# Moving the xdt and bw evacuations of the Mamba scan from ScalarE to VectorE, with the PE, ScalarE and VectorE trip orders rearranged to match

A Trainium2 kernel in raw Bass, reviewed for correctness before it was run.

## The reference

~~~python
import numpy as np
import jax
import jax.numpy as jnp
def _softmax(x, axis=-1):
    return jax.nn.softmax(x, axis=axis)
def _gelu(x):
    return jax.nn.gelu(x, approximate=True)
def _silu(x):
    return jax.nn.silu(x)
def _sigmoid(x):
    return jax.nn.sigmoid(x)
def _layernorm(x, axis=-1, eps=1e-05):
    m = jnp.mean(x, axis=axis, keepdims=True)
    v = jnp.var(x, axis=axis, keepdims=True)
    return (x - m) / jnp.sqrt(v + eps)
def _scatter_add(tgt, idx, src, axis=0):
    return tgt.at[idx].add(src)
def _segment_sum(src, seg, n):
    return jax.ops.segment_sum(src, seg, n)
kernel_name = 'mk_prb_d1_jaxref_r8_249ffe'
def setup_inputs(seed: int=0):
    np.random.seed(seed)
    _w = jnp.asarray
    def _L0_attn_setup():
        import jax, jax.numpy as jnp
        import numpy as np
        D_MODEL = 128
        D_STATE = 64
        D_CONV = 4
        EXPAND = 2
        HEADDIM = 128
        NGROUPS = 1
        D_INNER = EXPAND * D_MODEL
        NHEADS = D_INNER // HEADDIM
        CONV_DIM = D_INNER + 2 * NGROUPS * D_STATE
        D_IN_PROJ = 2 * D_INNER + 2 * NGROUPS * D_STATE + NHEADS
        BATCH, SEQLEN = (2, 256)
        DT_MIN, DT_MAX, DT_FLOOR = (0.001, 0.1, 0.0001)
        RMS_EPS = 1e-05
        def _mamba2_forward(u, in_proj_w, conv_w, conv_b, dt_bias, A_log, D_param, norm_w, out_proj_w):
            B, L, _ = u.shape
            zxbcdt = jnp.einsum('bld,ed->ble', u, in_proj_w)
            z = zxbcdt[..., :D_INNER]
            xBC = zxbcdt[..., D_INNER:D_INNER + CONV_DIM]
            dt = jax.nn.softplus(zxbcdt[..., D_INNER + CONV_DIM:] + dt_bias)
            xc = jnp.swapaxes(xBC, 1, 2)
            xc = jax.lax.conv_general_dilated(xc, conv_w, window_strides=(1,), padding=[(D_CONV - 1, 0)], feature_group_count=CONV_DIM)
            xc = jax.nn.silu(xc + conv_b[None, :, None])
            xBC = jnp.swapaxes(xc, 1, 2)
            x = xBC[..., :D_INNER].reshape(B, L, NHEADS, HEADDIM)
            Bmat = xBC[..., D_INNER:D_INNER + D_STATE]
            Cmat = xBC[..., D_INNER + D_STATE:]
            A = -jnp.exp(A_log)
            def step(state, inp):
                dt_t, x_t, B_t, C_t = inp
                dA = jnp.exp(dt_t * A)[:, :, None, None]
                state = state * dA + dt_t[:, :, None, None] * x_t[:, :, :, None] * B_t[:, None, None, :]
                y_t = jnp.einsum('bhpn,bn->bhp', state, C_t) + D_param[None, :, None] * x_t
                return (state, y_t)
            state0 = jnp.zeros((B, NHEADS, HEADDIM, D_STATE), u.dtype)
            inputs = (jnp.moveaxis(dt, 1, 0), jnp.moveaxis(x, 1, 0), jnp.moveaxis(Bmat, 1, 0), jnp.moveaxis(Cmat, 1, 0))
            _, ys = jax.lax.scan(step, state0, inputs)
            y = jnp.moveaxis(ys, 0, 1).reshape(B, L, D_INNER)
            yg = y * jax.nn.silu(z)
            rms = jax.lax.rsqrt(jnp.mean(yg * yg, axis=-1, keepdims=True) + RMS_EPS)
            yn = yg * rms * norm_w
            return jnp.einsum('ble,de->bld', yn, out_proj_w)
        key = jax.random.key(seed)
        ks = jax.random.split(key, 8)
        u = jax.random.normal(ks[0], (BATCH, SEQLEN, D_MODEL), jnp.float32)
        in_proj_w = jax.random.normal(ks[1], (D_IN_PROJ, D_MODEL), jnp.float32) * 0.02
        conv_w = jax.random.normal(ks[2], (CONV_DIM, 1, D_CONV), jnp.float32) * 0.2
        conv_b = jax.random.normal(ks[3], (CONV_DIM,), jnp.float32) * 0.02
        dt = jnp.exp(jax.random.uniform(ks[4], (NHEADS,)) * (jnp.log(DT_MAX) - jnp.log(DT_MIN)) + jnp.log(DT_MIN))
        dt = jnp.maximum(dt, DT_FLOOR)
        dt_bias = dt + jnp.log(-jnp.expm1(-dt))
        A_log = jnp.log(jax.random.uniform(ks[5], (NHEADS,), minval=1.0, maxval=16.0))
        D_param = jnp.ones((NHEADS,), jnp.float32)
        norm_w = jnp.ones((D_INNER,), jnp.float32)
        out_proj_w = jax.random.normal(ks[6], (D_MODEL, D_INNER), jnp.float32) * 0.02
        return {'u': u, 'in_proj_w': in_proj_w, 'conv_w': conv_w, 'conv_b': conv_b, 'dt_bias': dt_bias, 'A_log': A_log, 'D_param': D_param, 'norm_w': norm_w, 'out_proj_w': out_proj_w}
    _L0_attn_in = _L0_attn_setup()
    def _L0_ffn_setup():
        import jax, jax.numpy as jnp
        import numpy as np
        N_EMBED = 128
        HIDDEN = int(2 / 3 * 4 * N_EMBED)
        NUM_EXPERTS = 8
        TOP_K = 2
        key = jax.random.key(seed)
        ks = jax.random.split(key, 5)
        B, T, C, E, H = (2, 256, N_EMBED, NUM_EXPERTS, HIDDEN)
        s = 0.02
        return {'x': jax.random.normal(ks[0], (B, T, C), dtype=jnp.float32), 'gate_w': jax.random.normal(ks[1], (E, C), dtype=jnp.float32) * s, 'w1': jax.random.normal(ks[2], (E, H, C), dtype=jnp.float32) * s, 'w2': jax.random.normal(ks[3], (E, H, C), dtype=jnp.float32) * s, 'w3': jax.random.normal(ks[4], (E, C, H), dtype=jnp.float32) * s}
    _L0_ffn_in = _L0_ffn_setup()
    _d = {'L0_attn_u': _L0_attn_in['u'], 'L0_attn_in_proj_w': _L0_attn_in['in_proj_w'], 'L0_attn_conv_w': _L0_attn_in['conv_w'], 'L0_attn_conv_b': _L0_attn_in['conv_b'], 'L0_attn_dt_bias': _L0_attn_in['dt_bias'], 'L0_attn_A_log': _L0_attn_in['A_log'], 'L0_attn_D_param': _L0_attn_in['D_param'], 'L0_attn_norm_w': _L0_attn_in['norm_w'], 'L0_attn_out_proj_w': _L0_attn_in['out_proj_w'], 'L0_ffn_gate_w': _L0_ffn_in['gate_w'], 'L0_ffn_w1': _L0_ffn_in['w1'], 'L0_ffn_w2': _L0_ffn_in['w2'], 'L0_ffn_w3': _L0_ffn_in['w3']}
    _x0 = _d['L0_attn_u']
    _d['L0_attn_u'] = jax.random.normal(jax.random.fold_in(jax.random.key(seed), 1), (2, 2048, 128), dtype=_x0.dtype)
    del _x0
    return _d
def reference(L0_attn_u, L0_attn_in_proj_w, L0_attn_conv_w, L0_attn_conv_b, L0_attn_dt_bias, L0_attn_A_log, L0_attn_D_param, L0_attn_norm_w, L0_attn_out_proj_w, L0_ffn_gate_w, L0_ffn_w1, L0_ffn_w2, L0_ffn_w3):
    def _L0_attn_ref(u, in_proj_w, conv_w, conv_b, dt_bias, A_log, D_param, norm_w, out_proj_w):
        import jax, jax.numpy as jnp
        import numpy as np
        D_MODEL = 128
        D_STATE = 64
        D_CONV = 4
        EXPAND = 2
        HEADDIM = 128
        NGROUPS = 1
        D_INNER = EXPAND * D_MODEL
        NHEADS = D_INNER // HEADDIM
        CONV_DIM = D_INNER + 2 * NGROUPS * D_STATE
        D_IN_PROJ = 2 * D_INNER + 2 * NGROUPS * D_STATE + NHEADS
        BATCH, SEQLEN = (2, 256)
        DT_MIN, DT_MAX, DT_FLOOR = (0.001, 0.1, 0.0001)
        RMS_EPS = 1e-05
        def _mamba2_forward(u, in_proj_w, conv_w, conv_b, dt_bias, A_log, D_param, norm_w, out_proj_w):
            B, L, _ = u.shape
            zxbcdt = jnp.einsum('bld,ed->ble', u, in_proj_w)
            z = zxbcdt[..., :D_INNER]
            xBC = zxbcdt[..., D_INNER:D_INNER + CONV_DIM]
            dt = jax.nn.softplus(zxbcdt[..., D_INNER + CONV_DIM:] + dt_bias)
            xc = jnp.swapaxes(xBC, 1, 2)
            xc = jax.lax.conv_general_dilated(xc, conv_w, window_strides=(1,), padding=[(D_CONV - 1, 0)], feature_group_count=CONV_DIM)
            xc = jax.nn.silu(xc + conv_b[None, :, None])
            xBC = jnp.swapaxes(xc, 1, 2)
            x = xBC[..., :D_INNER].reshape(B, L, NHEADS, HEADDIM)
            Bmat = xBC[..., D_INNER:D_INNER + D_STATE]
            Cmat = xBC[..., D_INNER + D_STATE:]
            A = -jnp.exp(A_log)
            def step(state, inp):
                dt_t, x_t, B_t, C_t = inp
                dA = jnp.exp(dt_t * A)[:, :, None, None]
                state = state * dA + dt_t[:, :, None, None] * x_t[:, :, :, None] * B_t[:, None, None, :]
                y_t = jnp.einsum('bhpn,bn->bhp', state, C_t) + D_param[None, :, None] * x_t
                return (state, y_t)
            state0 = jnp.zeros((B, NHEADS, HEADDIM, D_STATE), u.dtype)
            inputs = (jnp.moveaxis(dt, 1, 0), jnp.moveaxis(x, 1, 0), jnp.moveaxis(Bmat, 1, 0), jnp.moveaxis(Cmat, 1, 0))
            _, ys = jax.lax.scan(step, state0, inputs)
            y = jnp.moveaxis(ys, 0, 1).reshape(B, L, D_INNER)
            yg = y * jax.nn.silu(z)
            rms = jax.lax.rsqrt(jnp.mean(yg * yg, axis=-1, keepdims=True) + RMS_EPS)
            yn = yg * rms * norm_w
            return jnp.einsum('ble,de->bld', yn, out_proj_w)
        return _mamba2_forward(u, in_proj_w, conv_w, conv_b, dt_bias, A_log, D_param, norm_w, out_proj_w)
    def _L0_ffn_ref(x, gate_w, w1, w2, w3):
        import jax, jax.numpy as jnp
        import numpy as np
        N_EMBED = 128
        HIDDEN = int(2 / 3 * 4 * N_EMBED)
        NUM_EXPERTS = 8
        TOP_K = 2
        B, T, C = x.shape
        E = gate_w.shape[0]
        xt = x.reshape(-1, C)
        N = xt.shape[0]
        logits = jnp.einsum('nc,ec->ne', xt, gate_w)
        top_vals, top_idx = jax.lax.top_k(logits, TOP_K)
        top_w = jax.nn.softmax(top_vals.astype(jnp.float32), axis=-1).astype(x.dtype)
        route = jnp.zeros((N, E), dtype=x.dtype)
        route = route.at[jnp.arange(N)[:, None], top_idx].set(top_w)
        h1 = jnp.einsum('nc,ehc->enh', xt, w1)
        h2 = jnp.einsum('nc,ehc->enh', xt, w2)
        act = jax.nn.silu(h1) * h2
        expert_out = jnp.einsum('enh,ech->enc', act, w3)
        out = jnp.einsum('ne,enc->nc', route, expert_out)
        return out.reshape(B, T, C)
    x = L0_attn_u
    xn = _layernorm(x, axis=-1)
    x = x + _L0_attn_ref(xn, L0_attn_in_proj_w, L0_attn_conv_w, L0_attn_conv_b, L0_attn_dt_bias, L0_attn_A_log, L0_attn_D_param, L0_attn_norm_w, L0_attn_out_proj_w) + _L0_ffn_ref(xn, L0_ffn_gate_w, L0_ffn_w1, L0_ffn_w2, L0_ffn_w3)
    return x
_drawn_inputs = setup_inputs
def setup_inputs(seed=0):
    import zlib
    import numpy as np
    out = dict(_drawn_inputs(seed))
    spreads = {'L0_attn_D_param': (1.0, 0.6), 'L0_attn_norm_w': (1.0, 0.6)}
    factors = {'L0_attn_dt_bias': 8.0,
     'L0_attn_A_log': 8.0,
     'L0_ffn_gate_w': 8.0,
     'L0_ffn_w1': 8.0,
     'L0_ffn_w2': 8.0,
     'L0_ffn_w3': 8.0,
     'L0_attn_conv_b': 4.535}
    for name, (base, spread) in spreads.items():
        noise = np.random.default_rng([zlib.crc32(name.encode()), seed]).standard_normal(out[name].shape)
        drawn = base * np.exp(spread * noise) if base else spread * noise
        out[name] = jnp.asarray(drawn.astype(out[name].dtype))
    for name, factor in factors.items():
        out[name] = (out[name] * factor).astype(out[name].dtype)
    return out
~~~

## The kernel before

This version passed the check below.

Parts that the change does not touch are left out, as marked.

~~~python
from contextlib import ExitStack
import concourse.bass as bass
from concourse import mybir
F32 = mybir.dt.float32
U32 = mybir.dt.uint32
I32 = mybir.dt.int32
ALU = mybir.AluOpType
ACT = mybir.ActivationFunctionType
AX = mybir.AxisListType
P = 128
LN_EPS = 1e-5
RMS_EPS = 1e-5
DECAY_FLOOR = -104.0
TOP_K = 2
OOB = 65535
def rolled(eng, n, head, tail, unroll, body, done=0):
    first = -(-head // unroll)
    last = (n - tail) // unroll
    for s in range(done, first * unroll):
        body(s // unroll, s % unroll)
    with eng.Fori(first, last, 1) as g:
        for u in range(unroll):
            body(g, u)
    for s in range(last * unroll, n):
        body(s // unroll, s % unroll)
def fixed(i):
    return isinstance(i, int)
def from_(i, k):
    return not fixed(i) or i >= k
def before(i, n):
    return not fixed(i) or i < n
def build(nc, u, in_projT, conv_w, conv_b, dt_bias, A_log, D_param, norm_w, out_projT, gateT, w1T, w2T, w3T, out):
    BATCH, SEQ, D = u.shape
    N = BATCH * SEQ
    TILES = N // P
    Q = 4
    KC = Q // BATCH
    QUADS = TILES // Q
    E, HID = w1T.shape[1], w1T.shape[2]
    DI = norm_w.shape[0] * norm_w.shape[1]
    HEADS = dt_bias.shape[0]
    CONV = conv_b.shape[0] * conv_b.shape[1]
    TAPS = conv_w.shape[2]
    DS = (CONV - DI) // 2
    CT = CONV // P
    HALO = TAPS - 1
    W = Q * P
    SL_ = KC * P
    NL = E + HEADS
    HC = -(-HID // P)
    BLOCKS = (N * TOP_K) // P + E
    ROW = D + 2
    XD = 4
    LAG = 3
    R8 = 8
    assert D == P and HEADS == 2 and DI == HEADS * P and DS == 64 and BLOCKS % R8 == 0 and CT == 3
    with ExitStack() as ctx:
        def sb(name, shape, dt=F32):
            return ctx.enter_context(nc.sbuf_tensor(name, shape, dt))
        def sem(name):
            return ctx.enter_context(nc.semaphore(name))
        def sems(name, n):
            return [sem(f"{name}{k}") for k in range(n)]
        sorted_rows = nc.dram_tensor("sorted_rows", [BLOCKS * P, ROW], F32, kind="Internal").ap()
        slot_rows = nc.dram_tensor("slot_rows", [N * TOP_K, D], F32, kind="Internal").ap()
        ecum_rows = nc.dram_tensor("ecum_rows", [TILES * HEADS, P], F32, kind="Internal").ap()
# ... lines 67 to 87 left out
        EW = 2 * HID + HC * D
# ... lines 89 to 100 left out
        WORK = 24 * 1024 + 512
# ... lines 102 to 144 left out
        FILL = 8
        fill = carve([FILL, ROW])
        lg = carve([TILES, NL])
        V = [carve([TILES, E]) for _ in range(4)]
        VT = [carve([E, TILES]) for _ in range(5)]
# ... lines 150 to 174 left out
        bank = [ctx.enter_context(nc.psum_tensor(f"bank{k}", [P, 512], F32)) for k in range(8)]
# ... lines 176 to 199 left out
        r_exp = sem("dt_exp_ready")
        r_den = sem("series_divisor_ready")
        r_inv = sem("series_divisor_inverted")
        r_na = sem("exp_a_log_ready")
        r_a = sem("decays_ready")
        r_cum = sem("cumulated_ready")
        r_ecum = sem("ecum_ready")
        r_tot = sem("chunk_decays_ready")
        r_ecT = sem("ecum_transposed")
        r_ecS = sem("ecum_copied")
        r_ecD = sem("ecum_stored")
        r_wo = sem("w_out_ready")
        sc_in = sem("rows_scattered")
        p_pre, p_z, p_T, p_G, p_D, p_st, p_y, p_O = (
            sem(n) for n in ("conv_in_projected", "z_projected", "x_transposed", "bc_product", "decay_sums",
                             "state_added", "y_ready", "out_projected"))
        s_pre, s_z, s_xs, s_ed, s_sq = (sem(n) for n in ("pre_copied", "z_silued", "conv_silued", "decays_exped",
                                                         "squares_ready"))
        s_xdt, s_bw = sem("xdt_ready"), sem("bw_ready")
        v_halo, v_tap, v_conv, v_gT, v_mT, v_S, v_ye, v_yg, v_ms, v_out = (
            sem(n) for n in ("halo_copied", "tap_added", "conv_ready", "gT_ready", "mT_ready", "state_ready",
                             "y_skip_added", "y_gated", "mean_square_ready", "mamba_added"))
        g_sq = sem("squares_summed")
        g_rms, g_ce, g_aU = sem("rms_ready"), sem("ce_ready"), sem("aU_ready")
        e_in = sems("ecum_in", 2)
        c_in = sems("c_copied", 2)
        m_in = sems("block_in", R8)
        m_pad = sem("pad_zeroed")
        m_T, m_h1, m_h2, m_ta, m_o = (sem(n) for n in ("rows_transposed", "h1_ready", "h2_ready",
                                                       "act_transposed", "expert_out_ready"))
        m_xg, m_s, m_a, m_aT, m_yo = (sem(n) for n in ("rowsT_ready", "silu_ready", "act_ready", "actT_ready",
                                                       "expert_rows_ready"))
        m_out = sems("expert_rows_out", R8)
        y_in = sems("slots_in", QUADS)
        f_sum, f_res = sem("slots_summed"), sem("result_ready")
        o_out = sem("result_out")
        block = ctx.enter_context(nc.Block())
        def tiles_view(dram):
            return dram.rearrange("b (i k p) d -> i p b k d", k=KC, p=P)
        u_v, out_v = tiles_view(u), tiles_view(out)
        slots_v = slot_rows.rearrange("(b i k p s) d -> i p b k (s d)", b=BATCH, k=KC, p=P, s=TOP_K)
        ecum_v = ecum_rows.rearrange("(i m h) t -> i h m t", m=Q, h=HEADS)
        sorted_v = sorted_rows.rearrange("(n p) r -> n p r", p=P)
        DECAY_HEADS = [(1, bank[7]), (0, bank[4])]
        def quad(t, i):
            return t[:, bass.ds(Q * i, Q)]
        def take_over_b(eng):
            eng.wait_ge(a_row, TOP_K * QUADS)
            eng.wait_ge(f_out, 16 * BLOCKS // FILL)
# ... lines 249 to 251 left out
        def _(sp):
            def load_x(g, w):
# ... lines 254 to 259 left out
                if fixed(i) and i == 1:
                    sp.dma_start(w_small[:, 0:E], gateT).then_inc(wts_route, 16)
                    sp.dma_start(w_small[:, E:NL], in_projT[:, 2 * DI + 2 * DS:]).then_inc(wts_route, 16)
            def small_weights():
                sp.dma_start(b_dt[:, :], dt_bias.partition_broadcast(P)).then_inc(wts, 16)
# ... lines 265 to 287 left out
            def feed(g, w):
# ... lines 289 to 292 left out
                for h in range(HEADS):
                    sp.dma_start(ebc[w][DS * h:DS * h + DS],
                                 src[h].partition_broadcast(DS)).then_inc(e_in[w], 16)
                sp.wait_ge(s_xs, 3 * i + 3)
                if from_(i, 2):
                    sp.wait_ge(p_G, i - 1)
                for h in range(HEADS):
                    sp.dma_start(cd[w][DS * h:DS * h + DS, :], bcT[w][DS:2 * DS, :]).then_inc(c_in[w], 16)
            rolled(sp, QUADS, 2, 0, 2, feed)
            sp.wait_ge(sc_in, 16 * TOP_K * TILES)
            sp.wait_ge(v_conv, CT * QUADS)
            sp.wait_ge(s_xs, CT * QUADS)
            def load_block(g, w):
                if from_(g, 1):
# ... lines 307 to 317 left out
        def _(gp):
# ... lines 319 to 346 left out
            def ln(g, w):
# ... lines 348 to 351 left out
                gp.tensor_tensor(ve[w], mean_var[w][:, :, 1], eps_c[:, :], ALU.add).then_inc(a_ve, 1)
                gp.tensor_tensor(nmean[w], mean_var[w][:, :, 0], minus_c[:, :], ALU.mult).then_inc(a_ve, 1)
                gp.wait_ge(a_ve, 2 * i + 2)
                gp.tensor_tensor(rstd[w], ve[w], neg_half[:, :], ALU.pow).then_inc(a_rstd, 1)
                gp.wait_ge(a_rstd, i + 1)
                gp.tensor_tensor(nbias[w], nmean[w], rstd[w], ALU.mult).then_inc(a_nb, 1)
            gp.wait_ge(c_done, 11 + TOP_K * BATCH)
            rolled(gp, QUADS, XD, 0, XD, ln)
# ... lines 360 to 389 left out
            def make_aU(i):
                for h, _ in DECAY_HEADS:
                    if i >= 1:
                        gp.wait_ge(p_D, HEADS * i)
                    gp.tensor_tensor(aU[:, h, :].rearrange("p (m t) -> p m t", m=Q),
                                     upper[:, :].unsqueeze(1).to_broadcast([P, Q, P]),
                                     quad(a_all, i)[:, :, h].unsqueeze(2).to_broadcast([P, Q, P]),
                                     ALU.mult).then_inc(g_aU, 1)
            def make_ce(q):
                v = q % 2
                gp.wait_ge(c_in[v], 16 * HEADS * (q // 2 + 1))
                gp.wait_ge(e_in[v], 16 * HEADS * (q // 2 + 1))
                if q >= 1:
                    gp.wait_ge(p_y, KC * q)
                gp.tensor_tensor(ce, cd[v], ebc[v].rearrange("p m t -> p (m t)"), ALU.mult).then_inc(g_ce, 1)
            all_rows = [(s, r) for r in range(TILES) for s in range(TOP_K)]
            def scatter(n):
# ... lines 407 to 414 left out
            for i in range(1, QUADS + 2):
# ... lines 416 to 427 left out
                if i >= 2:
                    gp.wait_ge(v_ms, i - 1)
                    if i >= 4:
                        gp.wait_ge(v_out, i - 3)
                    gp.tensor_tensor(rms[i % 2], ms[i % 2], neg_half[:, :], ALU.pow).then_inc(g_rms, 1)
                if i > 1:
# ... lines 434 to 445 left out
        def _(act):
            def norm(g, w):
                i = XD * g + w
                if from_(i, 2):
                    act.wait_ge(a_tr, i - 1)
                    act.activation(xnT[:, bass.ds(W * (i - 2), W)], bank[(w - 2) % XD][:, :],
                                   ACT.Copy).then_inc(a_cpT, 1)
                if before(i, QUADS):
                    act.wait_ge(a_nb, i + 1)
# ... lines 455 to 461 left out
            def evac_pre(g, w, cs):
                i = 2 * g + w
                for c in cs:
                    act.wait_ge(p_pre, CT * i + c + 1)
                    if from_(i, 1):
                        act.wait_ge(v_halo, i)
                        act.wait_ge(s_xs, CT * (i - 1) + c + 1)
                    act.activation(pre[w][:, c, :, HALO:],
                                   bank[c % 2][:, :].rearrange("p (b t) -> p b t", b=BATCH), ACT.Copy)
                    act.activation(conv[:, c, :], bank[c % 2][:, :], ACT.Copy,
                                   scale=w_conv[:, c, TAPS - 1:TAPS]).then_inc(s_pre, 1)
            def silu_z(g, w):
                i = 2 * g + w
                for h in range(HEADS):
                    act.wait_ge(p_z, HEADS * i + h + 1)
                    if from_(i, 2):
                        act.wait_ge(v_yg, HEADS * (i - 1))
                    act.activation(zs[w][:, h, :], bank[1 - h][:, :], ACT.Silu).then_inc(s_z, 1)
            def silu_conv(g, w):
                i = 2 * g + w
                for c in range(CT):
                    act.wait_ge(v_conv, CT * i + c + 1)
                    if from_(i, 2):
                        act.wait_ge(p_T, CT * (i - 1))
                        act.wait_ge(p_G, i - 1)
                        act.wait_ge(v_yg, HEADS * (i - 1))
                        act.wait_ge(g_ce, i - 1)
                    act.activation(xT[w][:, c, :] if c < HEADS else bcT[w], conv[:, c, :], ACT.Silu,
                                   bias=b_conv[:, c:c + 1]).then_inc(s_xs, 1)
            act.wait_ge(wts, 128)
            for h in range(HEADS):
                f_ = act.activation(w_out[:, h, :], w_out[:, h, :], ACT.Copy, scale=w_norm[:, h:h + 1])
            f_.then_inc(r_wo, 1)
            act.activation(neg_a[:, :], a_log[:, :], ACT.Exp).then_inc(r_na, 1)
            act.wait_ge(r_abs, 1)
            act.activation(sp_[4], sp_[3], ACT.Exp, scale=-1.0).then_inc(r_exp, 1)
            evac_pre(0, 0, range(CT))
            act.wait_ge(r_d, 1)
            act.activation(ex_top, tn[2], ACT.Exp).then_inc(r_ex, 1)
            act.wait_ge(r_cum, 1)
            C2 = TILES * HEADS
            act.activation(ecum.rearrange("p r h -> p (r h)"), bank[3][:, 0:C2], ACT.Exp).then_inc(r_ecum, 1)
            act.activation(w_end[:, :, :].rearrange("p r h -> p (r h)"), bank[3][:, C2:2 * C2], ACT.Exp)
            for h in range(HEADS):
                t = act.activation(e_tot[DS * h:DS * h + DS, :],
                                   bank[3][DS * h:DS * h + DS, 2 * C2 + h:3 * C2:HEADS], ACT.Exp)
            t.then_inc(r_tot, 1)
            act.wait_ge(r_ecT, 1)
            act.activation(ecT[0:C2, :], bank[2][0:C2, 0:P], ACT.Copy).then_inc(r_ecS, 1)
            act.wait_ge(a_row, TOP_K * QUADS)
            act.wait_ge(a_lg, QUADS)
            silu_z(0, 0)
            silu_conv(0, 0)
            def scan(g, w):
                i = 2 * g + w
                q, r, v = i - 1, i - 2, 1 - w
                has_q = from_(i, 1) and before(i, QUADS + 1)
                has_i = before(i, QUADS)
                def decays(n):
                    h, src = DECAY_HEADS[n]
                    act.wait_ge(p_D, HEADS * q + n + 1)
                    if from_(i, 2):
                        act.wait_ge(v_mT, HEADS * (q - 1) + n + 1)
                    act.activation(ed[h], src[:, :], ACT.Exp).then_inc(s_ed, 1)
                if has_q:
                    decays(0)
                    for h in range(HEADS):
                        act.wait_ge(p_T, CT * q + h + 1)
                        if from_(i, 3):
                            act.wait_ge(p_y, KC * (q - 1))
                        for m in range(Q):
                            t = act.activation(xdt[v][:, m, h, :], bank[2 + h][:, P * m:P * m + P], ACT.Copy,
                                               scale=quad(dt_all, q)[:, m, h:h + 1])
                        t.then_inc(s_xdt, 1)
                if has_i:
                    evac_pre(g, w, (0,))
                if has_q:
                    decays(1)
                    act.wait_ge(p_T, CT * q + 3)
                    if from_(i, 2):
                        act.wait_ge(p_st, q)
                    else:
                        take_over_b(act)
                    for m in range(Q):
                        for h in range(HEADS):
                            t = act.activation(bw[:, m, h, :], bank[2][:, P * m:P * m + DS], ACT.Copy,
                                               scale=quad(w_end, q)[:, m, h:h + 1])
                    t.then_inc(s_bw, 1)
                if has_i:
                    evac_pre(g, w, (1,))
                if from_(i, 2):
                    for h in range(HEADS):
                        act.wait_ge(v_yg, HEADS * r + h + 1)
                        if from_(i, 3):
                            act.wait_ge(g_sq, r)
                        act.activation(sq[:, h, :], yg[:, h, :], ACT.Square).then_inc(s_sq, 1)
                if has_i:
                    evac_pre(g, w, (2,))
                    silu_z(g, w)
                    silu_conv(g, w)
            rolled(act, QUADS + 1, 4, 1, 2, scan, done=1)
            def evac_rows(i, w):
                v = w % 2
                act.wait_ge(m_T, i + 1)
                if from_(i, 2):
                    act.wait_ge(m_h2, i - 1)
                act.activation(xg[v], bank[2 + v][:, 0:P], ACT.Copy).then_inc(m_xg, 1)
            for w in range(2):
                evac_rows(w, w)
            scan(QUADS // 2, 1)
            def moe(g, w):
                j = R8 * g + w
                v = w % 2
                if before(j, BLOCKS):
                    act.wait_ge(m_h1, j + 1)
                    if from_(j, 2):
                        act.wait_ge(m_a, j - 1)
                    act.activation(s1[v][:, 0:HID], bank[v][:, 0:HID], ACT.Silu).then_inc(m_s, 1)
                if from_(j, 1) and before(j + 1, BLOCKS):
                    evac_rows(j + 1, w + 1)
                if from_(j, 2):
                    o = (w - 2) % R8
                    act.wait_ge(m_o, j - 1)
                    if from_(j, R8 + 2):
                        act.wait_ge(m_out[o], 16 * (g if w >= 2 else g - 1))
                    act.activation(yo[o], bank[4][:, 0:D], ACT.Copy).then_inc(m_yo, 1)
            rolled(act, BLOCKS + 2, R8 + 2, 3, R8, moe)
            for i in range(QUADS):
                act.wait_ge(f_res, i + 1)
                for b in range(BATCH):
                    act.dma_start(out_v[i][:, b], res[i][:, KC * b:KC * b + KC, :]).then_inc(o_out, 16)
            act.wait_ge(o_out, 16 * BATCH * QUADS)
        @block.vector
        def _(ve_):
# ... lines 596 to 607 left out
            def ln(g, w):
# ... lines 609 to 615 left out
                def copy_rows(s):
                    ve_.tensor_copy(quad(rows[:, s], i - LAG)[:, :, 0:D], xn[o]).then_inc(a_row, 1)
                if from_(i, LAG):
                    ve_.wait_ge(a_norm, i - LAG + 1)
# ... lines 620 to 641 left out
            def halo(g, w):
                i, v = 2 * g + w, 1 - w
                ve_.wait_ge(s_pre, CT * i)
                ve_.tensor_copy(pre[w][:, :, :, 0:HALO].rearrange("p s b t -> p (s b) t"),
                                pre[v][:, :, :, SL_:SL_ + HALO].rearrange("p s b t -> p (s b) t")
                                ).then_inc(v_halo, 1)
            def conv_taps(g, w, c):
                i = 2 * g + w
                if c == 0:
                    ve_.wait_ge(v_halo, i + 1)
                o = conv[:, c, :].rearrange("p (b t) -> p b t", b=BATCH)
                for k in range(HALO):
                    if k == 0:
                        ve_.wait_ge(s_pre, CT * i + c + 1)
                    else:
                        ve_.wait_ge(v_tap, (HALO - 1) * (CT * i + c) + k)
                    ve_.scalar_tensor_tensor(out=o, in0=pre[w][:, c, :, k:k + SL_], scalar=w_conv[:, c, k:k + 1],
                                             in1=o, op0=ALU.mult, op1=ALU.add
                                             ).then_inc(v_tap if k < HALO - 1 else v_conv, 1)
            for w in range(2):
                h0 = ve_.memset(pre[w][:, :, :, 0:HALO].rearrange("p s b t -> p (s b) t"), 0.0)
            h0.then_inc(v_halo, 1)
            ve_.wait_ge(c_done, 11 + TOP_K * BATCH)
            ve_.wait_ge(a_lg, QUADS)
# ... lines 666 to 715 left out
            def state_step(q, k):
                if k == 0:
                    ve_.wait_ge(p_st, q + 1)
                    if from_(q, 1):
                        ve_.wait_ge(p_y, KC * q)
                        ve_.wait_ge(v_S, KC * q)
                    else:
                        ve_.wait_ge(s_zero, 1)
                else:
                    ve_.wait_ge(p_y, KC * q + 1)
                    ve_.wait_ge(v_S, KC * q + 1)
                for b in range(BATCH):
                    m = KC * b + k
                    s = ve_.scalar_tensor_tensor(
                        out=state[b][1 - k][:, :], in0=state[b][k][:, :],
                        scalar=e_tot[:, bass.ds(Q * q + m, 1)], in1=bank[7][:, P * m:P * m + P],
                        op0=ALU.mult, op1=ALU.add)
                s.then_inc(v_S, 1)
            def gate(r, w):
                for h in range(HEADS):
                    ve_.wait_ge(p_y, KC * (r + 1))
                    if from_(r, 1):
                        ve_.wait_ge(p_O, r)
                        ve_.wait_ge(s_sq, HEADS * r)
                    ve_.scalar_tensor_tensor(out=yg[:, h, :], in0=xT[w][:, h, :], scalar=d_skip[:, h:h + 1],
                                             in1=bank[5 + h][:, :], op0=ALU.mult, op1=ALU.add).then_inc(v_ye, 1)
                for h in range(HEADS):
                    ve_.wait_ge(v_ye, HEADS * r + h + 1)
                    ve_.wait_ge(s_z, HEADS * r + h + 1)
                    ve_.tensor_tensor(yg[:, h, :], yg[:, h, :], zs[w][:, h, :], ALU.mult).then_inc(v_yg, 1)
            def expert_offsets():
                link(ve_.tensor_tensor(be[0:1], block_no[:, :].unsqueeze(2).to_broadcast([1, BLOCKS, E]),
                                       en[4][0:1].unsqueeze(1).to_broadcast([1, BLOCKS, E]), ALU.is_ge))
                link(ve_.tensor_reduce(bn[0:1], be[0:1], AX.X, ALU.add))
                link(ve_.tensor_scalar(bn[0:1], bn[0:1], float(E - 1), None, ALU.min))
                ve_.memset(expert_off[:, 0:2], 0.0)
                ve_.tensor_scalar(expert_off[:, 2:], bn[0:1], float(EW), None, ALU.mult).then_inc(r_off, 1)
            def mean_square(r, w, sums):
                ve_.wait_ge(p_O, r + 1)
                if from_(r, 2):
                    ve_.wait_ge(g_rms, r - 1)
                ve_.tensor_scalar(ms[w], sums[:, 0:Q], 1.0 / DI, RMS_EPS, ALU.mult, ALU.add).then_inc(v_ms, 1)
            def add_mamba(r, w):
                ve_.wait_ge(g_rms, r + 1)
                for m in range(Q):
                    a = acc[:, Q * r + m, :]
                    o = ve_.scalar_tensor_tensor(out=a, in0=bank[4][:, P * m:P * m + P],
                                                 scalar=rms[w][:, m:m + 1], in1=a, op0=ALU.mult, op1=ALU.add)
                o.then_inc(v_out, 1)
            def scan(g, w):
                i = 2 * g + w
                q, r, v = i - 1, i - 2, 1 - w
                has_q = from_(i, 1) and before(i, QUADS + 1)
                has_r = from_(i, 2)
                has_i = before(i, QUADS)
                if has_r:
                    gate(r, w)
                if from_(i, 3):
                    add_mamba(r - 1, v)
                if has_i:
                    halo(g, w)
                    conv_taps(g, w, 0)
                if has_q:
                    if not from_(i, 2):
                        take_over_b(ve_)
                    ve_.wait_ge(p_G, q + 1)
                    ve_.tensor_tensor(gT.rearrange("p (m t) -> p m t", m=Q),
                                      bank[3][:, :].rearrange("p (m t) -> p m t", m=Q),
                                      mid(upper[:, :], Q, P), ALU.mult).then_inc(v_gT, 1)
                if has_i:
                    conv_taps(g, w, 1)
                if has_q:
                    ve_.wait_ge(v_gT, q + 1)
                    for n, (h, _) in enumerate(DECAY_HEADS):
                        ve_.wait_ge(s_ed, HEADS * q + n + 1)
                        if from_(i, 2):
                            ve_.wait_ge(p_y, KC * q)
                        ve_.tensor_tensor(mT[h], ed[h], gT, ALU.mult).then_inc(v_mT, 1)
                if has_q:
                    state_step(q, 0)
                if has_i:
                    conv_taps(g, w, 2)
                elif has_q:
                    expert_offsets()
                if has_r:
                    mean_square(r, w, bank[2])
                if has_q:
                    state_step(q, 1)
            rolled(ve_, QUADS + 1, 4, 1, 2, scan, done=1)
            ve_.wait_ge(s_xs, CT * QUADS)
            for v in range(2):
                z = ve_.memset(am[v][:, HID:], 0.0)
            z.then_inc(m_pad, 1)
            gate(QUADS - 1, 1)
            add_mamba(QUADS - 2, 0)
            def moe(g, w):
                j = R8 * g + w
# ... lines 813 to 818 left out
                if before(j, BLOCKS):
# ... lines 820 to 823 left out
                    ve_.scalar_tensor_tensor(out=am[v][:, 0:HID], in0=bank[5 + v][:, 0:HID],
                                             scalar=xin[w][:, D:D + 1], in1=s1[v][:, 0:HID],
                                             op0=ALU.mult, op1=ALU.mult).then_inc(m_a, 1)
            moe(0, 0)
            moe(0, 1)
# ... lines 829 to 834 left out
            for i in range(QUADS):
                ve_.wait_ge(y_in[i], 16 * BATCH)
                ve_.tensor_tensor(res[i], ys[i][:, :, 0, :], ys[i][:, :, 1, :], ALU.add).then_inc(f_sum, 1)
                ve_.wait_ge(f_sum, i + 1)
                ve_.tensor_tensor(res[i], res[i], quad(acc, i), ALU.add).then_inc(f_res, 1)
        @block.tensor
        def _(pe):
# ... lines 842 to 864 left out
            pe.wait_ge(a_cpTs, QUADS)
            def project_conv(g, w, c):
                i = 2 * g + w
                if c < 2 and from_(i, 1):
                    pe.wait_ge(s_z, HEADS * (i - 1) + 2 - c)
                if c == 2:
                    pe.wait_ge(s_pre, CT * i + 1)
                pe.matmul(bank[c % 2][:, :], w_in[:, DI + P * c:DI + P * c + P], xnT[:, bass.ds(W * i, W)],
                          start=True, stop=True).then_inc(p_pre, 1)
            def project_z(g, w, h):
                i = 2 * g + w
                pe.wait_ge(s_pre, CT * i + 2 + h)
                pe.matmul(bank[1 - h][:, :], w_in[:, P * h:P * h + P], xnT[:, bass.ds(W * i, W)],
                          start=True, stop=True).then_inc(p_z, 1)
# ... lines 879 to 895 left out
            pe.wait_ge(r_ecS, 1)
            def scan(g, w):
                i = 2 * g + w
                q, r, v = i - 1, i - 2, 1 - w
                has_q = from_(i, 1) and before(i, QUADS + 1)
                def decays(n):
                    h, to = DECAY_HEADS[n]
                    pe.wait_ge(g_aU, HEADS * q + n + 1)
                    if from_(i, 2) and n == 0:
                        pe.wait_ge(v_S, KC * q)
                    if from_(i, 3) and n == 1:
                        pe.wait_ge(v_out, r)
                    pe.matmul(to[:, :], after[:, :], aU[:, h, :], start=True, stop=True).then_inc(p_D, 1)
                if has_q:
                    decays(0)
                    for h in range(HEADS):
                        pe.wait_ge(s_xs, CT * q + h + 1)
                        if from_(i, 2):
                            pe.wait_ge(s_bw if h == 0 else v_gT, q)
                        if from_(i, 3) and h == 0:
                            pe.wait_ge(v_ms, r)
                        for m in range(Q):
                            t = pe.transpose(bank[2 + h][:, P * m:P * m + P], xT[v][:, h, P * m:P * m + P], ident[:, :])
                        t.then_inc(p_T, 1)
                if before(i, QUADS):
                    project_conv(g, w, 0)
                if has_q:
                    decays(1)
                    pe.wait_ge(s_xs, CT * q + 3)
                    pe.wait_ge(s_xdt, HEADS * q + 1)
                    for m in range(Q):
                        t = pe.transpose(bank[2][:, P * m:P * m + P], bcT[v][:, P * m:P * m + P], ident[:, :])
                    t.then_inc(p_T, 1)
                if before(i, QUADS):
                    project_conv(g, w, 1)
                if has_q:
                    pe.wait_ge(c_in[v], 16 * HEADS * (g + w))
                    pe.wait_ge(s_xdt, HEADS * q + 2)
                    for m in range(Q):
                        t = pe.matmul(bank[3][:, P * m:P * m + P], bcT[v][0:DS, P * m:P * m + P],
                                      cd[v][0:DS, P * m:P * m + P], start=True, stop=True)
                    t.then_inc(p_G, 1)
                if before(i, QUADS):
                    project_conv(g, w, 2)
                if before(i, QUADS):
                    project_z(g, w, 0)
                if has_q:
                    pe.wait_ge(s_xdt, HEADS * (q + 1))
                    pe.wait_ge(s_bw, q + 1)
                    pe.wait_ge(s_ed, HEADS * q + 1)
                    for m in range(Q):
                        for h in range(HEADS):
                            t = pe.matmul(bank[7][DS * h:DS * h + DS, P * m:P * m + P], bw[:, m, h, :],
                                          xdt[v][:, m, h, :], start=True, stop=True)
                    t.then_inc(p_st, 1)
                if from_(i, 2):
                    pe.wait_ge(v_yg, HEADS * (r + 1))
                    pe.wait_ge(r_wo, 1)
                    pe.wait_ge(g_sq, r + 1)
                    if has_q:
                        pe.wait_ge(s_ed, HEADS * q + 2)
                        pe.wait_ge(s_bw, q + 1)
                    else:
                        pe.wait_ge(m_xg, 2)
                        pe.wait_ge(v_out, r)
                    for m in range(Q):
                        for h in range(HEADS):
                            pe.matmul(bank[4][:, P * m:P * m + P], yg[:, h, P * m:P * m + P], w_out[:, h, :],
                                      start=(h == 0), stop=(h == HEADS - 1))
                        t = pe.matmul(bank[2 if has_q else 3][:, m:m + 1], sq_sum[:, P * m:P * m + P], ones[:, 0:1],
                                      start=True, stop=True)
                    t.then_inc(p_O, 1)
                if before(i, QUADS):
                    project_z(g, w, 1)
                if has_q:
                    pe.wait_ge(v_mT, HEADS * (q + 1))
                    pe.wait_ge(g_ce, q + 1)
                    if from_(i, 2):
                        pe.wait_ge(v_ye, HEADS * q)
                    else:
                        pe.wait_ge(r_dest, 1)
                        pe.wait_ge(s_zero, 1)
                    for k in range(KC):
                        if k > 0:
                            pe.wait_ge(v_S, KC * q + k)
                        elif from_(i, 2):
                            pe.wait_ge(v_S, KC * q)
                        for b in range(BATCH):
                            m = KC * b + k
                            for h in range(HEADS):
                                o = bank[5 + h][:, P * m:P * m + P]
                                pe.matmul(o, xdt[v][:, m, h, :], mT[h][:, P * m:P * m + P], start=True, stop=False)
                                t = pe.matmul(o, state[b][k][DS * h:DS * h + DS, :],
                                              ce[DS * h:DS * h + DS, P * m:P * m + P], start=False, stop=True)
                        t.then_inc(p_y, 1)
            rolled(pe, QUADS + 1, 4, 1, 2, scan, done=1)
            pe.wait_ge(wts_moe, 16 * (2 + HC))
            pe.wait_ge(r_off, 1)
            def turn_rows(g, w):
                j = R8 * g + w
                v = w % 2
                pe.wait_ge(m_in[w], 16 * (g + 1))
                if from_(j, 2):
                    pe.wait_ge(m_xg, j - 1)
                if fixed(j) and j == 3:
                    pe.wait_ge(v_ms, QUADS)
                pe.transpose(bank[2 + v][:, 0:P], xin[w][:, 0:D], ident[:, :]).then_inc(m_T, 1)
            pe.wait_ge(s_bw, QUADS)
            pe.wait_ge(v_gT, QUADS)
            pe.wait_ge(v_ms, QUADS - 1)
            pe.wait_ge(s_z, HEADS * QUADS)
            for w in range(2):
                turn_rows(0, w)
            offs = []
            def moe(g, w):
                j = R8 * g + w
                v = w % 2
                if w == 0:
                    n = R8 + 2 if before(j, BLOCKS) else 2
                    _, offs[:] = nc.values_load_multi_w_load_instructions(
                        expert_off[0:1, bass.ds(R8 * g, n)], engines=[mybir.EngineType.PE],
                        min_val=0, max_val=(E - 1) * EW,
                        skip_runtime_bounds_check_because="VectorE has clamped the expert to 0 .. E - 1")
                if before(j, BLOCKS):
                    off = offs[w + 2]
                    pe.wait_ge(m_xg, j + 1)
# ... lines 1022 to 1027 left out
                    elif j == 0:
                        pe.wait_ge(v_ye, HEADS * QUADS)
                    pe.matmul(bank[5 + v][:, 0:HID], xg[v], w_exp[:, bass.ds(off + HID, HID)], start=True, stop=True
                              ).then_inc(m_h2, 1)
                if from_(j, 1) and before(j + 1, BLOCKS):
                    turn_rows(g if w < R8 - 1 else g + 1, (w + 1) % R8)
                if from_(j, 1) and before(j, BLOCKS + 1):
# ... lines 1035 to 1039 left out
                    else:
                        pe.wait_ge(v_S, KC * QUADS)
                    for k in range(HC):
                        t = pe.transpose(bank[7][:, P * k:P * k + P], am[1 - v][:, P * k:P * k + P], ident[:, :])
                    t.then_inc(m_ta, 1)
                if from_(j, 2):
# ... lines 1046 to 1049 left out
                    else:
                        pe.wait_ge(v_out, QUADS)
                    for k in range(HC):
                        t = pe.matmul(bank[4][:, 0:D], amT[v][:, P * k:P * k + P],
# ... lines 1054 to 1059 left out
def kernel(**inputs):
# ... lines 1061 to 1082 left out
    for name, x in laid.items():
        x = np.ascontiguousarray(x)
        arrays["in_" + name] = x
        args.append(nc.dram_tensor("in_" + name, x.shape, mybir.dt.from_np(x.dtype), kind="ExternalInput").ap())
    out = nc.dram_tensor("out_0", laid["u"].shape, F32, kind="ExternalOutput").ap()
# ... lines 1088 to 1091 left out
~~~

## The change

ScalarE spends sixteen small scaled copies per scan trip on evacuating the transposed x and B from PSUM into `xdt` and `bw`. The change replaces them with four wide VectorE multiplies that take `dt_all` and `w_end` as broadcast operands, and renames the semaphores to `v_xdt` and `v_bw`. VectorE now runs `add_mamba` before `gate`, and PE issues `project_conv(…, 1)` ahead of the B transposes, so that neither engine waits long for the other. The work-area takeover moves with the first writer: VectorE takes over before `bw`, ScalarE before `sq` in trip 2.

~~~diff
--- before.py
+++ after.py
@@ -214,12 +214,12 @@
             sem(n) for n in ("conv_in_projected", "z_projected", "x_transposed", "bc_product", "decay_sums",
                              "state_added", "y_ready", "out_projected"))
         s_pre, s_z, s_xs, s_ed, s_sq = (sem(n) for n in ("pre_copied", "z_silued", "conv_silued", "decays_exped",
                                                          "squares_ready"))
-        s_xdt, s_bw = sem("xdt_ready"), sem("bw_ready")
-        v_halo, v_tap, v_conv, v_gT, v_mT, v_S, v_ye, v_yg, v_ms, v_out = (
-            sem(n) for n in ("halo_copied", "tap_added", "conv_ready", "gT_ready", "mT_ready", "state_ready",
-                             "y_skip_added", "y_gated", "mean_square_ready", "mamba_added"))
+        v_halo, v_tap, v_conv, v_xdt, v_bw, v_gT, v_mT, v_S, v_ye, v_yg, v_ms, v_out = (
+            sem(n) for n in ("halo_copied", "tap_added", "conv_ready", "xdt_ready", "bw_ready", "gT_ready",
+                             "mT_ready", "state_ready", "y_skip_added", "y_gated", "mean_square_ready",
+                             "mamba_added"))
         g_sq = sem("squares_summed")
         g_rms, g_ce, g_aU = sem("rms_ready"), sem("ce_ready"), sem("aU_ready")
         e_in = sems("ecum_in", 2)
         c_in = sems("c_copied", 2)
@@ -513,9 +513,9 @@
             silu_z(0, 0)
             silu_conv(0, 0)
             def scan(g, w):
                 i = 2 * g + w
-                q, r, v = i - 1, i - 2, 1 - w
+                q, r = i - 1, i - 2
                 has_q = from_(i, 1) and before(i, QUADS + 1)
                 has_i = before(i, QUADS)
                 def decays(n):
                     h, src = DECAY_HEADS[n]
@@ -524,33 +524,17 @@
                         act.wait_ge(v_mT, HEADS * (q - 1) + n + 1)
                     act.activation(ed[h], src[:, :], ACT.Exp).then_inc(s_ed, 1)
                 if has_q:
                     decays(0)
-                    for h in range(HEADS):
-                        act.wait_ge(p_T, CT * q + h + 1)
-                        if from_(i, 3):
-                            act.wait_ge(p_y, KC * (q - 1))
-                        for m in range(Q):
-                            t = act.activation(xdt[v][:, m, h, :], bank[2 + h][:, P * m:P * m + P], ACT.Copy,
-                                               scale=quad(dt_all, q)[:, m, h:h + 1])
-                        t.then_inc(s_xdt, 1)
                 if has_i:
                     evac_pre(g, w, (0,))
                 if has_q:
                     decays(1)
-                    act.wait_ge(p_T, CT * q + 3)
-                    if from_(i, 2):
-                        act.wait_ge(p_st, q)
-                    else:
-                        take_over_b(act)
-                    for m in range(Q):
-                        for h in range(HEADS):
-                            t = act.activation(bw[:, m, h, :], bank[2][:, P * m:P * m + DS], ACT.Copy,
-                                               scale=quad(w_end, q)[:, m, h:h + 1])
-                    t.then_inc(s_bw, 1)
                 if has_i:
                     evac_pre(g, w, (1,))
                 if from_(i, 2):
+                    if fixed(i) and i == 2:
+                        take_over_b(act)
                     for h in range(HEADS):
                         act.wait_ge(v_yg, HEADS * r + h + 1)
                         if from_(i, 3):
                             act.wait_ge(g_sq, r)
@@ -767,18 +751,33 @@
                 q, r, v = i - 1, i - 2, 1 - w
                 has_q = from_(i, 1) and before(i, QUADS + 1)
                 has_r = from_(i, 2)
                 has_i = before(i, QUADS)
+                if from_(i, 3):
+                    add_mamba(r - 1, v)
                 if has_r:
                     gate(r, w)
-                if from_(i, 3):
-                    add_mamba(r - 1, v)
+                if has_q:
+                    for h in range(HEADS):
+                        ve_.wait_ge(p_T, CT * q + h + 1)
+                        if from_(i, 3):
+                            ve_.wait_ge(p_y, KC * (q - 1))
+                        ve_.tensor_tensor(xdt[v][:, :, h, :], bank[2 + h][:, :].rearrange("p (m t) -> p m t", m=Q),
+                                          quad(dt_all, q)[:, :, h].unsqueeze(2).to_broadcast([P, Q, P]),
+                                          ALU.mult).then_inc(v_xdt, 1)
+                    ve_.wait_ge(p_T, CT * q + 3)
+                    if from_(i, 2):
+                        ve_.wait_ge(p_st, q)
+                    else:
+                        take_over_b(ve_)
+                    for h in range(HEADS):
+                        b_ = ve_.tensor_tensor(bw[:, :, h, :], bank[2][:, :].rearrange("p (m n) -> p m n", m=Q)[:, :, 0:DS],
+                                               quad(w_end, q)[:, :, h].unsqueeze(2).to_broadcast([P, Q, DS]), ALU.mult)
+                    b_.then_inc(v_bw, 1)
                 if has_i:
                     halo(g, w)
                     conv_taps(g, w, 0)
                 if has_q:
-                    if not from_(i, 2):
-                        take_over_b(ve_)
                     ve_.wait_ge(p_G, q + 1)
                     ve_.tensor_tensor(gT.rearrange("p (m t) -> p m t", m=Q),
                                       bank[3][:, :].rearrange("p (m t) -> p m t", m=Q),
                                       mid(upper[:, :], Q, P), ALU.mult).then_inc(v_gT, 1)
@@ -910,9 +909,9 @@
                     decays(0)
                     for h in range(HEADS):
                         pe.wait_ge(s_xs, CT * q + h + 1)
                         if from_(i, 2):
-                            pe.wait_ge(s_bw if h == 0 else v_gT, q)
+                            pe.wait_ge(v_bw if h == 0 else v_gT, q)
                         if from_(i, 3) and h == 0:
                             pe.wait_ge(v_ms, r)
                         for m in range(Q):
                             t = pe.transpose(bank[2 + h][:, P * m:P * m + P], xT[v][:, h, P * m:P * m + P], ident[:, :])
@@ -920,18 +919,18 @@
                 if before(i, QUADS):
                     project_conv(g, w, 0)
                 if has_q:
                     decays(1)
+                if before(i, QUADS):
+                    project_conv(g, w, 1)
+                if has_q:
                     pe.wait_ge(s_xs, CT * q + 3)
-                    pe.wait_ge(s_xdt, HEADS * q + 1)
+                    pe.wait_ge(v_xdt, HEADS * q + 1)
                     for m in range(Q):
                         t = pe.transpose(bank[2][:, P * m:P * m + P], bcT[v][:, P * m:P * m + P], ident[:, :])
                     t.then_inc(p_T, 1)
-                if before(i, QUADS):
-                    project_conv(g, w, 1)
-                if has_q:
                     pe.wait_ge(c_in[v], 16 * HEADS * (g + w))
-                    pe.wait_ge(s_xdt, HEADS * q + 2)
+                    pe.wait_ge(v_xdt, HEADS * q + 2)
                     for m in range(Q):
                         t = pe.matmul(bank[3][:, P * m:P * m + P], bcT[v][0:DS, P * m:P * m + P],
                                       cd[v][0:DS, P * m:P * m + P], start=True, stop=True)
                     t.then_inc(p_G, 1)
@@ -939,10 +938,10 @@
                     project_conv(g, w, 2)
                 if before(i, QUADS):
                     project_z(g, w, 0)
                 if has_q:
-                    pe.wait_ge(s_xdt, HEADS * (q + 1))
-                    pe.wait_ge(s_bw, q + 1)
+                    pe.wait_ge(v_xdt, HEADS * (q + 1))
+                    pe.wait_ge(v_bw, q + 1)
                     pe.wait_ge(s_ed, HEADS * q + 1)
                     for m in range(Q):
                         for h in range(HEADS):
                             t = pe.matmul(bank[7][DS * h:DS * h + DS, P * m:P * m + P], bw[:, m, h, :],
@@ -953,9 +952,9 @@
                     pe.wait_ge(r_wo, 1)
                     pe.wait_ge(g_sq, r + 1)
                     if has_q:
                         pe.wait_ge(s_ed, HEADS * q + 2)
-                        pe.wait_ge(s_bw, q + 1)
+                        pe.wait_ge(v_bw, q + 1)
                     else:
                         pe.wait_ge(m_xg, 2)
                         pe.wait_ge(v_out, r)
                     for m in range(Q):
@@ -999,9 +998,9 @@
                     pe.wait_ge(m_xg, j - 1)
                 if fixed(j) and j == 3:
                     pe.wait_ge(v_ms, QUADS)
                 pe.transpose(bank[2 + v][:, 0:P], xin[w][:, 0:D], ident[:, :]).then_inc(m_T, 1)
-            pe.wait_ge(s_bw, QUADS)
+            pe.wait_ge(v_bw, QUADS)
             pe.wait_ge(v_gT, QUADS)
             pe.wait_ge(v_ms, QUADS - 1)
             pe.wait_ge(s_z, HEADS * QUADS)
             for w in range(2):
~~~

## The check

The check is the build for the chip, then a run in the instruction-level simulator with its race detector on. The run must end, and the outputs must be finite and agree with the reference within bounds. The ways it can end:

A. it passes
B. a data race: two accesses to the same memory (SBUF, PSUM or DRAM) that nothing orders, a PSUM bank conflict among them
C. a semaphore race: a wait that different increments can meet, or an increment or clear that is not ordered with a wait and can change what the wait sees
D. deadlock or hang: instructions wait on each other for ever, whether the build finds the cycle, the simulator stops, or the run times out
E. NaN or inf turns up in an output or on the way
F. wrong values: finite, but they differ from the reference by more than the check allows
G. a read of memory that was never written or still holds another tile's data, or an access out of bounds
H. the build refuses the kernel: no space, an operand or instruction that the hardware rules do not allow, or a check of the builder such as low-precision accumulation
I. the chip stops the program with an error

## The review, before the run

Sizes used: QUADS = 8, Q = 4, KC = 2, HEADS = 2, CT = 3. Scan trips run i = 1..8 through `rolled` (4..7 in the hardware loop), plus a tail with i = 9. In trip i, q = i-1 and r = i-2.

**Bank 2.** PE writes x head 0 after `v_bw >= q` and, from i = 3, `v_ms >= r`. VectorE reads it at `p_T >= 3q+1` and raises `v_xdt` to 2q+1. PE waits for exactly that before the B transposes. VectorE reads B at `p_T >= 3q+3` and raises `v_bw` to q+1. PE waits for that before the square-sum columns, which `mean_square` reads before the next trip's `v_ms` wait. Every handover is closed.

**Bank 3.** Head 1 is written after `v_gT >= q` and read into `xdt`. The G product follows `v_xdt >= 2q+2`, and `gT` reads it after `p_G`. By the Trainium skill's PSUM page, any two engines on one bank and quadrant must be ordered, and here they are. While VectorE reads one of banks 2 and 3, PE may write the other, which is legal.

**Banks 4 and 7.** `decays(1)` waits for `v_out >= r`, now raised first in VectorE's trip. `decays(0)` waits for `v_S >= KC*q`. The later writes wait for `s_ed`. All hold.

**`xdt`, `bw` reuse.** `xdt[v]` returns two trips later behind `p_y >= KC*(q-1)`, the full count of that buffer's last reader. `bw` waits for `p_st >= q`. PE waits for `v_xdt` and `v_bw` before the state product.

**Counts.** `v_xdt` rises by 2 and `v_bw` by 1 per trip, from VectorE alone, ending at 16 and 8. `pe.wait_ge(v_bw, QUADS)` is reachable.

**Deadlock.**
- `add_mamba(r-1)` needs `g_rms >= r`. GpSimd gives it in its trip i-1 after `v_ms >= r`, which VectorE raised in trip i-1.
- The `p_T >= 3q+3` wait now stands before `halo`. PE reaches that transpose with `s_z` and `s_xs` from ScalarE's trip i-1, `v_out` from VectorE's first step, and `v_xdt`, raised just before. Neither `halo(i)` nor `conv_taps(i)` is needed.
- - Of VectorE's semaphores, `evac_pre(i)` itself waits only for `v_halo >= i`, from trip i-1.
- `p_st`, `p_O` and `p_y` each depend only on VectorE steps before the waiting step.
- In trip 8 the projections drop out and no wait loses its producer.

**Waits ScalarE lost.** Its `p_T`, `p_y` and `p_st` waits around `xdt` and `bw` are gone. `silu_conv` still names `p_T`, `p_G`, `v_yg` and `g_ce`; `decays` names `v_mT`; `evac_pre` names `v_halo` and `s_xs`. Nothing visible leaned on the removed ones.

**Operands produced elsewhere.** `w_end` comes from ScalarE before `silu_conv(0, 0)`, so `p_T` (through `s_xs`) orders it for VectorE. `dt_all` feeds the decays, and PE's `g_aU` wait precedes `p_T`. If VectorE itself writes `dt_all`, in lines left out, the Trainium skill's VectorE page says program order alone does not make a same-engine read-after-write safe, but this round trip does.

**Shapes and rules.** Input and output are `[P, 4, 128]` for `xdt` and `[P, 4, 64]` for `bw`. The broadcast has the form of `make_aU`. Only one tensor input is in PSUM, all are fp32, and all start at partition 0. Dynamic offsets already appear on VectorE. The arithmetic is the same fp32 product.

**Least trusted place.** `take_over_b(act)` moves from before `bw` in trip 1 to before `sq` in trip 2. In between, ScalarE writes `pre`, `conv`, `ed`, `zs[1]`, `xT[1]` and `bcT[1]`. `pre`, `conv` and `ed` are in use earlier. `xT[1]` and `bcT[1]` wait for `v_conv`, which VectorE raises after its own takeover. `zs[1]` head 0 has only `p_z`, which does not follow `v_bw`. It would race only if it shared bytes with `fill`, whose DMA `f_out` tracks. ScalarE already waits for `a_row` before `silu_z(0, 0)`, and the takeover stood immediately before `bw`, so `bw` and later `sq` look like ScalarE's users of that area. The carve list is not shown, so some doubt remains.

`s_xdt` and `s_bw` have no remaining use in the visible code.

Chances: A 83%, B 7%, C 1%, D 4%, E 0.5%, F 1%, G 1%, H 2%, I 0.5%.

Forecast: A

## The result

The version passed the check.

## Which parts matter

Each of these was run through the same check:

- the change without its part at lines 553 to 774 (from `for h in range(HEADS):`) of the kernel before: deadlocked ("DeadlockException: Deadlock detected! / simulate(): machine quiescent with 20 timeline(s) still parked — deadlock: /   core 0 I-1066: parked on SemWait { wait: SyncWait { sync_type: semaphore, id: 148, ant_name: Some("conv_in_projected"), wait_mode: sem_ge_imm, wait_value: Some(6), wait_reg: None }, receive_overhead_ns: 4 }")

## Why

The version passes because each bank and buffer that moved to VectorE keeps a complete handover in both directions. In scan trip `i`, `q = i - 1` and `r = i - 2`.

**The new producer, shown by a run.** With the change's part at lines 553 to 774 left out, the simulator deadlocked on `conv_in_projected` with a wait value of 6. Counting from the hunk headers, line 553 is the loop over `sq`. Line 774 is `add_mamba(r - 1, v)` in VectorE's `scan`, where the new evacuation block stands.

The wait `p_pre >= CT * i + c + 1` equals 6 only for `i = 1`, `c = 2`. The waiter is ScalarE at `evac_pre(g, w, (2,))`, late in its trip 1. The increment it needs is PE's `project_conv(g, w, 2)`. Earlier in PE's trip 1 stands `pe.wait_ge(v_xdt, HEADS * q + 1)`, after `project_conv(g, w, 1)` has raised `p_pre` to 5. Without VectorE's block nothing raises `v_xdt`, so PE stops there and ScalarE starves. The message names neither engine; this reading follows from the counts and the code order.

**Bank 2.** PE transposes x head 0 into it, and VectorE's read raises `v_xdt` to 2q+1. PE waits for that value before the B transposes. VectorE reads B after `p_T >= 3q+3`, and `b_.then_inc(v_bw, 1)` raises `v_bw` to q+1. PE waits for that before writing the square sums, which `mean_square` reads before `v_ms` lets the next trip in. A wait of `HEADS * q` before the B transposes would let PE write the bank during VectorE's read (not run).

**Bank 3.** The G product waits for `v_xdt >= 2q+2`, and the next head-1 transposes wait for `v_gT >= q`.

**Order inside VectorE's trip.** PE's `decays(1)` waits for `v_out >= r` from trip 3 on, and stands before the B transposes. VectorE's `add_mamba(r - 1, v)` raises that value, and now stands before VectorE's wait `p_T >= CT * q + 3`. With `add_mamba` placed after the `bw` block, VectorE would wait for the B transposes, and PE, earlier in its own order, for `v_out`: a cycle first closed in trip 3 (not run). Swapping only `gate` and `add_mamba` would close no such cycle, since `gate` needs nothing from PE's current trip (not run).

**Reuse.** `xdt[v]` returns two trips later behind `p_y >= KC * (q - 1)`. The single `bw` returns behind `p_st >= q`. Each is the full count of the last reader. `v_xdt` ends at 16 and `v_bw` at 8, so `pe.wait_ge(v_bw, QUADS)` is met.

**Takeover.** VectorE calls `take_over_b(ve_)` in trip 1 before its first `bw`, and ScalarE calls `take_over_b(act)` in trip 2 before its first `sq`. Both trips are in the unrolled head, so `fixed(i) and i == 2` is true there.

**Not settled.** One coarse part was left out; it also holds ScalarE's new `take_over_b(act)` call and the swap of `gate` and `add_mamba`. The version without it fails for want of a producer. That run says nothing about the takeover's new place, the order of `add_mamba`, or any single wait; for those there is only the clean full run and the reading above. The memory map is in left-out lines, so which buffers share bytes with `fill` cannot be read here.

## On a chip

No run on a chip is shown. By the Trainium skill's PSUM page, two engines on one bank and quadrant at the same time give an error and mostly wrong data on trn2, so the handovers of banks 2 and 3 between PE and VectorE must hold under real timing too. The semaphore waits in the code order them, and the simulator run, with its race detector and its comparison with the reference, is the only check shown.

## The review in hindsight

The forecast was right. The steps that decided it were the bank 2 and bank 3 handovers and the deadlock list. That list says PE reaches the B transposes with "`v_out` from VectorE's first step, and `v_xdt`, raised just before". The deadlock of the reduced version confirms that `v_xdt` from the new VectorE block is needed.

One argument was thinner than its wording. For `dt_all` the review says "this round trip does" order the operand, by way of `g_aU`. The visible `make_aU` reads `a_all`, and the writer of `dt_all` is in left-out lines, so the link was inferred.

The place it trusted least, the moved `take_over_b(act)`, caused no failure in the full run. No run isolates it.

It noted that `add_mamba` comes first and that PE gets `v_out` from that step before the B transposes, which is right; it did not spell out the cycle that a place after the `bw` block would close.

## What to carry to other kernels

When work moves from one engine to another, check that every renamed wait has a producer on the new engine. Here, leaving out the part that holds the producing block stopped the kernel in its first scan trip. The wait that a deadlock report names can lie downstream: solve its value for the trip and index, find the instruction that would raise it, and read backwards on that engine to the wait that blocks it. Two engines that share a bank and quadrant must be ordered whatever bytes they touch, so trace each bank's handover in both directions.
